# A change to a kernel

A Trainium2 kernel in Tile for eight cores. Each change is traced through the code before it is run; then its result is given, and at the end why.

## The inputs

From the reference program:

~~~python
kernel_name = 'mk_flamingo_gated_d1_seqx_r4_caf075'
~~~

The reference program's inputs, by name, type and shape, before any split over the cores:

~~~text
x: bfloat16 [32, 256, 256]
ctx_768: bfloat16 [32, 77, 192]
g_xattn: bfloat16 [1]
g_ffn: bfloat16 [1]
L0_xattn_Wq: bfloat16 [256, 256]
L0_xattn_bq: bfloat16 [256]
L0_xattn_Wk: bfloat16 [192, 256]
L0_xattn_bk: bfloat16 [256]
L0_xattn_Wv: bfloat16 [192, 256]
L0_xattn_bv: bfloat16 [256]
L0_xattn_W1: bfloat16 [256, 512]
L0_xattn_b1: bfloat16 [512]
L0_xattn_W2: bfloat16 [512, 256]
L0_xattn_b2: bfloat16 [256]
L0_ffn_gate_W: bfloat16 [256, 8]
L0_ffn_gate_b: bfloat16 [8]
L0_ffn_expert_W: bfloat16 [8, 256, 256]
L0_ffn_expert_b: bfloat16 [8, 256]
~~~

## The kernel

This version passes the check below.

~~~python
import numpy as np
import ml_dtypes
from concourse import mybir
import concourse.bass as bass
from concourse.libnrt import PhysicalAddress, get_dma_mask_from_physical, logical_to_physical_core_id
ALL = ("core_a", "core_b", "hbm")
BF = mybir.dt.bfloat16
F32 = mybir.dt.float32
ALU = mybir.AluOpType
ACTF = mybir.ActivationFunctionType
AX = mybir.AxisListType
ET = mybir.EngineType
NB = 4
PEB = (2, 3)
SA4 = True
M = 77
MB0 = 61
ORDER = """
-1.warm@1 0.ln1s 1.c@4 0.ln1r 0.c@7 3.c@6 0.ln1a 0.cev 1.ln1s 1.cev w10 0.tr1@0 0.k@1 0.tr1e 1.k@5 -1.tg1 -1.bq 0.kev^V 1.ln1r 0.q@7 1.kev^V
0.kb 0.ka^G 1.ln1a 0.qe 2.ln1s 1.kb w20 1.tr1@5 1.tr1e 0.mx0@02 1.ka^V 2.c@7 3.cev 0.mr01 1.q@4 2.ln1r 0.mr00 2.cev 0.mx1@52 2.ln1a^G 1.qe
0.mr10 2.k@7 1.v@0 2.kev 0.mr11 -1.tg2 1.mx0@46 3.k@1 0.mc 1.mr00 0.mT@2 3.kev 0.v@3 2.kb 0.mTe -1.b1 1.vev 3.kb^V 0.sA@41 3.ln1s 2.ka 0.vev
2.tr1@0 -1.tg 0.xA1 1.mr01 0.sB@3 2.tr1e^V 3.ka 0.xA0 1.mx1@61 0.vm -1.b2 2.q@0 1.mr10 0.xB 3.ln1r 1.mr11 2.xb 0.av@45 2.qe 1.mc 3.ln1a 0.xb
1.mT@7 0.rz 2.mx1@02 1.mTe^V 3.tr1@6 2.mr10 2.v@7 3.xb 3.tr1e 0.norm 1.sB@4 2.vev 2.mr11 1.xb 2.mx0@05 1.xB 0.w10@7 2.mr01 0.w11@2 2.vm 0.h0
-1.w2 1.sA@53 0.h1^V 1.vm 3.q@7 1.xA0 2.mr00 0.w2@2 3.qe^V 1.xA1 2.mc 3.mx0@05 0.ln2s 2.mT@3 1.av@47 3.mr00 0.ln2r 2.mTe 3.mr01 1.rz 2.sB@0
0.ln2a 2.xB w21 3.mx1@53 1.norm 0.tr2@1 3.mr11 1.w11@0 0.tr2e 3.mr10 0.g@7 1.h1 1.w10@1 0.g1 2.sA@35 1.h0 0.g3 0.g2 2.xA0 1.w2@7 3.mc 0.g4
2.xA1 3.mT@3 1.ln2s 0.cT@0 2.av@46 0.cTe 3.mTe^V 0.cb1 1.ln2r 3.v@3 1.ln2a 2.rz w20 1.tr2@1 2.norm 3.sB@5 1.tr2e 0.cb2 3.vev^V 3.xB 2.w11@4
1.g@1 2.w10@3 2.h1 1.g1 3.vm^V 2.h0 3.sA@50 1.g3 1.g2 2.w2@4 3.xA1 0.X0 0.X1^G 1.g4 3.xA0 0.e10 3.av@01 2.ln2s 0.X2^G 0.X3 2.ln2r 1.cT@3
0.e01 3.rz 1.cTe^V 0.e11 2.ln2a 1.cb1 0.e00 3.norm 2.tr2@0 0.e03 2.tr2e^V 3.w10@5 2.g@6 3.w11@0 3.h0 1.cb2 2.g1 0.e13 2.g3 2.g2 3.h1 0.e02
0.e12 2.g4 3.w2@03 0.y1 0.gat 1.X3^G 1.X2 2.cB1@6 3.ln2s 2.cT@1 2.cB0@5 2.cTe 1.e02 2.cS1 1.X1 2.cB2@1 3.ln2r 2.cB3@2 1.X0^G 2.X11 1.e12
2.cS3 3.ln2a 1.e13 2.cS2 1.e03 2.cS0 2.X10 2.X20 3.tr2@6 1.e11 2.X01 2.X21^G 3.tr2e 2.X30 1.e00 3.g@2 2.X31^G 1.e01 3.g1 1.e10 3.g3 3.g2
2.e011 1.y1 2.e111 2.e130 3.g4 1.gat 2.e021 2.e101 2.e131 2.e001 2.e031 2.X00 3.cB0@7 3.cB1@1 2.e020 3.cS1^V 3.cB3@5 2.e010 3.cS3 2.e120
3.cS0^V 2.e110 2.e121 3.X30^G 3.X10 2.e030 3.X31 2.e000 3.X00 2.e100 3.X11 3.cB2@5 3.X01 2.y1 3.e011 3.cT@6 3.e031 3.cS2 2.gat 3.cTe^V
3.e030 3.e001 3.X21 3.e010 3.X20 3.e000 3.e021 3.e020 3.e110 3.y0^V 3.e111 3.e130 3.gat 3.e100 3.e101 3.e120 3.e121 3.e131 3.y1 4.gat
"""
def input_shard_spec():
    return {"x": (ALL, None, None), "ctx_768": (ALL, None, None)}
def _consts():
    p = np.arange(128)
    parts = {}
    parts["ident"] = np.eye(128)
    rep = np.zeros((128, 256))
    for i in range(2):
        rep[np.arange(64), 64 * i + np.arange(64)] = 1.0
    for h in range(8):
        rep[MB0 + np.arange(16), 128 + 16 * h + np.arange(16)] = 1.0
    parts["rep"] = rep
    mA = (((p // 16) % 2)[:, None] == np.arange(2)[None, :]).astype(np.float64)
    parts["mA"] = np.repeat(mA, 64, axis=1)
    mB = (p[:, None] // 16 == np.arange(8)[None, :]).astype(np.float64)
    parts["mB"] = np.repeat(mB, 16, axis=1)
    c = np.arange(256)
    parts["mVA"] = ((c[None, :] // 16) % 2 == p[:, None] // 64).astype(np.float64)
    c = np.arange(128)
    mVB = ((c[None, :] // 16 == p[:, None] // 16) & ((p[:, None] % 16) >= 3)).astype(np.float64)
    parts["mVB"] = mVB
    parts["mVB2"] = mVB
    selA = np.zeros((128, 2, 2, 64))
    selB = np.zeros((128, 2, 8, 16))
    for mt in range(2):
        for j in range(4):
            for i in range(2):
                selA[32 * j + 4 * j + 2 * mt + i, mt, i, :] = -1.0
        for h in range(8):
            selB[4 * (h // 2) + 2 * mt + h % 2, mt, h, :] = -1.0
    parts["selA"] = selA.reshape(128, 256)
    parts["selB"] = selB.reshape(128, 256)
    offs, cols, o = {}, [], 0
    for k, v in parts.items():
        offs[k] = (o, v.shape[1])
        o += v.shape[1]
        cols.append(v)
    return np.concatenate(cols, axis=1).astype(ml_dtypes.bfloat16), offs
class Seg:
    __slots__ = ("name", "eng", "cost", "deps", "fn", "lat", "al", "fr", "b", "succ", "rel", "alt")
class Plan:
    def __init__(self):
        self.segs, self.by = [], {}
    def add(self, b, name, eng, cost, deps, fn, lat=0, al=(), fr=(), rel=0, alt=()):
        s = Seg()
        s.rel, s.alt = rel, alt
        s.b, s.name, s.eng, s.cost, s.fn, s.lat, s.al, s.fr = b, name, eng, cost, fn, lat, al, fr
        s.deps = []
        for d in deps:
            s.deps.append(self.by[d if isinstance(d, tuple) else (b, d)])
        s.succ = []
        for d in s.deps:
            d.succ.append(s)
        self.segs.append(s)
        self.by[(b, name)] = s
def kernel(tc, ins, outs):
    nc = tc.nc
    x, ctx, out = ins["x"], ins["ctx_768"], outs[0]
    cdata, coff = _consts()
    NA = coff["mA"][0]
    cdram = nc.inline_tensor(cdata, name="consts")
    scratch = [nc.dram_tensor(f"combs{b}", [8, 256], BF) for b in range(NB - 1)]
    from contextlib import ExitStack
    with ExitStack() as es:
        wp = es.enter_context(tc.sbuf_pool(name="wp", bufs=1))
        sb = es.enter_context(tc.sbuf_pool(name="sb", bufs=4))
        ps = es.enter_context(tc.psum_pool(name="ps", bufs=1))
        PS = ps.tile([128, 8, 512], F32, name="PS")
        xs = [wp.tile([128, 2, 256], BF, name=f"x{b}") for b in range(NB)]
        ct = wp.tile([M, NB, 256], BF, name="ct")
        cstA = wp.tile([128, NA], BF, name="cstA")
        cstB = wp.tile([128, cdata.shape[1] - NA], BF, name="cstB")
        C = {k: (cstA[:, o:o + n] if o < NA else cstB[:, o - NA:o - NA + n]) for k, (o, n) in coff.items()}
        mV = cstB[:, coff["mVA"][0] - NA:coff["mVA"][0] - NA + 512]
        Wq = wp.tile([128, 2, 256], BF, name="Wq")
        Wkv1 = wp.tile([128, 512], BF, name="Wkv1")
        Wkv2 = wp.tile([65, 512], BF, name="Wkv2")
        W1 = wp.tile([128, 2, 512], BF, name="W1")
        W2 = wp.tile([128, 4, 256], BF, name="W2")
        W2g = wp.tile([128, 4, 256], BF, name="W2g")
        We = wp.tile([128, 8, 2, 256], BF, name="We")
        Wg = wp.tile([128, 2, 8], BF, name="Wg")
        bE = wp.tile([128, 256], BF, name="bE")
        bq = wp.tile([128, 2], BF, name="bq")
        b1 = wp.tile([128, 4], BF, name="b1")
        b2bc = wp.tile([128, 256], BF, name="b2bc")
        b2g = wp.tile([128, 256], F32, name="b2g")
        bgz = wp.tile([128, 8], BF, name="bgz")
        ones = wp.tile([128, 128], BF, name="ones")
        g2 = wp.tile([128, 2], BF, name="g2")
        bqf = wp.tile([128, 2], F32, name="bqf")
        b1f = wp.tile([128, 4], F32, name="b1f")
        tg = wp.tile([128, 2], F32, name="tg")
        hg = wp.tile([128, 1], F32, name="hg")
        eps = wp.tile([128, 1], F32, name="eps")
        one = wp.tile([128, 1], F32, name="one")
        tie = wp.tile([128, 2, 8], F32, name="tie")
        xr = x.rearrange("b (p t) d -> b p t d", t=2)
        nB1 = coff["mVA"][0] - NA
        nc.sync.dma_start(out=xs[0][:], in_=xr[0])
        nc.scalar.dma_start(out=ct[:, :, 0:192], in_=ctx.rearrange("b m d -> m b d"))
        nc.scalar.preload_act_table_set("natural_log_exp_and_others")
        nc.sync.dma_start(out=cstA[:], in_=cdram[:, 0:NA])
        nc.sync.dma_start(out=Wkv1[:, 0:256], in_=ins["L0_xattn_Wk"][0:128])
        nc.sync.dma_start(out=Wq[:], in_=ins["L0_xattn_Wq"].rearrange("(k p) f -> p k f", p=128))
        nc.sync.dma_start(out=Wkv2[0:64, 0:256], in_=ins["L0_xattn_Wk"][128:192])
        nc.sync.dma_start(out=cstB[:, 0:nB1], in_=cdram[:, NA:NA + nB1])
        nc.sync.dma_start(out=xs[1][:], in_=xr[1])
        nc.sync.dma_start(out=Wkv1[:, 256:512], in_=ins["L0_xattn_Wv"][0:128])
        nc.sync.dma_start(out=Wkv2[0:64, 256:512], in_=ins["L0_xattn_Wv"][128:192])
        nc.sync.dma_start(out=cstB[:, nB1:], in_=cdram[:, NA + nB1:])
        nc.sync.dma_start(out=xs[2][:], in_=xr[2])
        nc.sync.dma_start(out=xs[3][:], in_=xr[3])
        nc.sync.dma_start(out=W1[:], in_=ins["L0_xattn_W1"].rearrange("(k p) f -> p k f", p=128))
        nc.sync.dma_start(out=W2[:], in_=ins["L0_xattn_W2"].rearrange("(k p) f -> p k f", p=128))
        nc.sync.dma_start(out=b1[:], in_=ins["L0_xattn_b1"][:].rearrange("(k p) -> p k", p=128))
        nc.sync.dma_start(out=We[:], in_=ins["L0_ffn_expert_W"].rearrange("e (k p) f -> p e k f", p=128))
        nc.gpsimd.dma_start(out=Wkv2[64:65, 0:256], in_=ins["L0_xattn_bk"][0:256].unsqueeze(0))
        nc.gpsimd.dma_start(out=bq[:], in_=ins["L0_xattn_bq"][:].rearrange("(k p) -> p k", p=128))
        nc.gpsimd.dma_start(out=Wkv2[64:65, 256:512], in_=ins["L0_xattn_bv"][0:256].unsqueeze(0))
        wz = wp.tile([128, 512], BF, name="wz")
        nc.vector.memset(ones[:], 1.0)
        nc.vector.memset(wz[:], 0.0)
        nc.vector.memset(eps[:], 1e-5)
        nc.vector.memset(one[:], 1.0)
        for e in range(8):
            nc.gpsimd.memset(tie[:, :, e:e + 1], 1.0 - e * 2.0 ** -22)
        nc.vector.memset(ct[:, :, 192:193], 1.0)
        nc.vector.memset(ct[:, :, 193:256], 0.0)
        nc.vector.memset(bgz[:], 0.0)
        mxs_all = wp.tile([128, NB, 2, 4, 32], BF, name="mxs")
        cmb_all = wp.tile([128, NB, 2, 128], BF, name="cmb")
        nc.vector.memset(mxs_all[:], 0.0)
        nc.vector.memset(cmb_all[:], 0.0)
        nc.vector.memset(bE[:], 0.0)
        nc.gpsimd.dma_start(out=g2[:, 0:1], in_=ins["g_xattn"][0:1].partition_broadcast(128))
        nc.gpsimd.dma_start(out=g2[:, 1:2], in_=ins["g_ffn"][0:1].partition_broadcast(128))
        nc.gpsimd.dma_start(out=b2bc[:], in_=ins["L0_xattn_b2"][0:256].partition_broadcast(128))
        nc.gpsimd.dma_start(out=Wg[:], in_=ins["L0_ffn_gate_W"].rearrange("(k p) f -> p k f", p=128))
        nc.gpsimd.dma_start(out=bgz[0:1, :], in_=ins["L0_ffn_gate_b"][0:8].unsqueeze(0))
        nc.gpsimd.dma_start(out=bE[0:8, :], in_=ins["L0_ffn_expert_b"][:, :])
        mxs = [mxs_all[:, b] for b in range(NB)]
        cmb = [cmb_all[:, b] for b in range(NB)]
        ys = [wp.tile([128, 2, 256], BF, name=f"y{b}") for b in range(NB)]
        lands = [wp.tile([128, 8, 512 if c < NB - 1 else 256], BF, name=f"land{c}") for c in range(NB + 1)]
        cc = es.enter_context(tc.collective(replica_groups=[list(range(8))], shared_outs=[l[:] for l in lands], sems=NB + 1))
        o = out.rearrange("(r b) (p t) d -> b p r (t d)", b=NB, p=128)
        def gather(c):
            b = min(c, NB - 1)
            f = slice(0, 512) if c < NB - 1 else slice(256 * (c - NB + 1), 256 * (c - NB + 2))
            mine = ys[b][:].rearrange("p t d -> p (t d)")[:, f]
            for arm in tc.SwitchCoreId([ET.Pool, ET.SP], n=512):
                rank = arm.logical % 8
                l0 = (arm.logical - rank) % 128
                node = arm.node_id_4
                phys = [logical_to_physical_core_id(l0 + r, node, trn_type="TRN2") for r in range(8)]
                pa = PhysicalAddress.from_phys(phys[0], node_id=node)
                if rank:
                    mask = get_dma_mask_from_physical(phys[rank], phys[0])
                    cc.remote_dma(lands[c][:, rank, :], mine, remote_sem=cc.sems[c],
                                  pid=pa.pnc, routing_id=pa.rid, dma_engine_mask=mask)
                else:
                    cc.wait_entry_barrier(synchronizes=[lands[c][:]])
                    n = sum(bin(get_dma_mask_from_physical(phys[r], phys[0])).count("1") for r in range(1, 8))
                    nc.sync.dma_start(out=o[b, :, 0, f], in_=mine)
                    cc.wait_inc(cc.sems[c], n, acquire=[lands[c][:]])
                    nc.sync.dma_start(out=o[b, :, 1:, f], in_=lands[c][:, 1:, :])
        ident = C["ident"]
        V, A, P, G = nc.vector, nc.scalar, nc.tensor, nc.gpsimd
        U = 131
        plan = Plan()
        BK = {}
        EN = {}
        engs = {"A": nc.scalar, "V": nc.vector, "G": nc.gpsimd}
        ab = wp.tile([128, 2], F32, name="ab")
        ex = wp.tile([128, 2], F32, name="ex")
        sg = wp.tile([128, 2], F32, name="sg")
        gn = wp.tile([128, 2], F32, name="gn")
        def tg1():
            G.tensor_scalar(ab[:], g2[:], 0.0, None, op0=ALU.max)
            G.tensor_scalar(gn[:], g2[:], 0.0, None, op0=ALU.min)
            G.tensor_tensor(ab[:], ab[:], gn[:], op=ALU.subtract)
            G.tensor_scalar(sg[:], g2[:], 0.0, 2.0, op0=ALU.is_ge, op1=ALU.mult)
        def tg2():
            A.activation(ex[:], ab[:], ACTF.Exp, scale=-2.0)
            A.activation(ab[:], ex[:], ACTF.Ln, bias=one[:, 0:1])
            A.activation(ab[:], ab[:], ACTF.Exp, scale=-1.0)
        def tg3():
            G.tensor_scalar(ex[:], ex[:], -1.0, 1.0, op0=ALU.mult, op1=ALU.add)
            G.tensor_tensor(ex[:], ex[:], ab[:], op=ALU.mult)
            G.tensor_scalar(sg[:], sg[:], -1.0, None, op0=ALU.add)
            G.tensor_tensor(tg[:], sg[:], ex[:], op=ALU.mult)
            G.tensor_scalar(hg[:], tg[:, 1:2], 0.5, None, op0=ALU.mult)
        def cvq():
            V.tensor_copy(bqf[:], bq[:])
        def cv1():
            V.tensor_copy(b1f[:], b1[:])
        plan.add(-1, "bq", "V", 70, [], cvq, rel=4300)
        plan.add(-1, "b1", "V", 70, [], cv1, rel=9500)
        def pre_w2():
            V.tensor_scalar(W2g[:], W2[:], tg[:, 0:1], None, op0=ALU.mult)
        def pre_b2():
            G.tensor_scalar(b2g[:], b2bc[:], tg[:, 0:1], None, op0=ALU.mult)
        def warm():
            pw = PS[:, BK[(-1, "pw")], :]
            for _ in range(7):
                P.matmul(pw, ones[:], wz[:], start=True, stop=True)
        plan.add(-1, "warm", "P", 3000, [], warm, al=(("pw", 1),), fr=("pw",), rel=300)
        plan.add(-1, "tg1", "G", 800, [], tg1, rel=5300)
        plan.add(-1, "tg2", "A", 700, ["tg1"], tg2)
        plan.add(-1, "tg", "G", 1000, ["tg2"], tg3)
        plan.add(-1, "b2", "G", 900, ["tg"], pre_b2, rel=7500)
        plan.add(-1, "w2", "V", 400, ["tg"], pre_w2, rel=10000)
        def batch(b):
            T = {}
            def eng(nm):
                return engs[EN.get((b, nm)) or plan.by[(b, nm)].eng]
            def cp(nm, dst, src):
                e = eng(nm)
                (A.copy if e is A else e.tensor_copy)(dst, src)
            def bank(nm):
                return PS[:, BK[(b, nm)], :]
            def halves(nm):
                return bank(nm).rearrange("p (a n) -> p a n", a=2)
            def acc(t):
                return bank("ya%d" % t)[:, 0:256] if b == NB - 1 else halves("ya")[:, t, :]
            def pair(nm):
                return PS[:, BK[(b, nm)]:BK[(b, nm)] + 2, :]
            def add(name, eng, cost, deps, fn, **kw):
                plan.add(b, name, eng, cost, deps, fn, **kw)
            def ln_stats(src, key):
                def f():
                    st = T[key + "st"] = sb.tile([128, 2, 6], F32, name=key + "st")
                    mv = T[key + "mv"] = sb.tile([128, 2, 2], F32, name=key + "mv")
                    for t in range(2):
                        V.bn_stats(st[:, t, :], acc(t) if src else xs[b][:, t, :])
                    for t in range(2):
                        V.bn_aggr(mv[:, t, :], st[:, t, :])
                return f
            def ln_rstd(key):
                def f():
                    rs = T[key + "rs"] = sb.tile([128, 2], F32, name=key + "rs")
                    A.activation(rs[:], T[key + "mv"][:, :, 1], ACTF.Ln, bias=eps[:, 0:1])
                    A.activation(rs[:], rs[:], ACTF.Exp, scale=-0.5)
                return f
            def ln_apply(src, key):
                def f():
                    d = T[key + "n"] = sb.tile([128, 2, 256], BF, name=key + "n")
                    for t in range(2):
                        eng("ln1a" if key == "a" else "ln2a").tensor_scalar(d[:, t, :], acc(t) if src else xs[b][:, t, :], T[key + "mv"][:, t, 0:1], T[key + "rs"][:, t:t + 1],
                                        op0=ALU.subtract, op1=ALU.mult)
                return f
            def tr(key):
                def f():
                    pt = bank(key + "pt").rearrange("p (k t n) -> p k t n", k=2, t=2)
                    for k in range(2):
                        for t in range(2):
                            P.matmul(pt[:, k, t, :], T[key + "n"][:, t, k * 128:(k + 1) * 128], ident, start=True, stop=True)
                return f
            def tr_ev(key):
                def f():
                    d = T[key + "T"] = sb.tile([128, 2, 256], BF, name=key + "T")
                    cp("tr1e" if key == "a" else "tr2e", d[:], halves(key + "pt"))
                return f
            def c_mm():
                pc = halves("pc")
                for k in range(2):
                    P.matmul(pc[:, k, :], ct[:, b, k * 128:k * 128 + 128], C["rep"][0:M, :], start=True, stop=True)
            def c_ev():
                T["c"] = sb.tile([128, 2, 256], BF, name="c")
                cp("cev", T["c"][:], halves("pc"))
            def k_mm():
                pk = bank("pk")[:, 0:160].rearrange("p (a n) -> p a n", a=2)
                c = T["c"]
                for mt in range(2):
                    s = slice(mt * 128, mt * 128 + 128)
                    P.matmul(pk[:, mt, :], Wkv1[:, s], c[:, 0, 64:144], start=True, stop=False)
                    P.matmul(pk[:, mt, :], Wkv2[:, s], c[0:65, 1, 64:144], start=False, stop=True)
            def k_ev():
                T["ks"] = sb.tile([128, 2, 80], BF, name="ks")
                cp("kev", T["ks"][:], bank("pk")[:, 0:160].rearrange("p (a n) -> p a n", a=2))
            def v_mm():
                pv = halves("pv")
                c = T["c"]
                for i in range(2):
                    s = slice(i * 128, i * 128 + 128)
                    P.matmul(pv[:, i, :], c[:, 0, s], Wkv1[:, 256:512], start=True, stop=False)
                    P.matmul(pv[:, i, :], c[0:65, 1, s], Wkv2[:, 256:512], start=False, stop=True)
            def v_ev():
                T["vs"] = sb.tile([128, 512], BF, name="vs")
                cp("vev", T["vs"][:], bank("pv"))
            en = "V" if b == 0 else "G"
            mA = C["mA"].rearrange("p (h m) -> p h m", h=2).unsqueeze(1).to_broadcast([128, 2, 2, 64])
            mB = C["mB"].rearrange("p (h m) -> p h m", h=8).unsqueeze(1).to_broadcast([128, 2, 8, 16])
            def ka():
                T["KA"] = sb.tile([128, 2, 2, 64], BF, name="KA")
                eng("ka").tensor_tensor(T["KA"][:], T["ks"][:, :, 0:64].unsqueeze(2).to_broadcast([128, 2, 2, 64]), mA, op=ALU.mult)
            def kb():
                T["KB"] = sb.tile([128, 2, 8, 16], BF, name="KB")
                eng("kb").tensor_tensor(T["KB"][:], T["ks"][:, :, 64:80].unsqueeze(2).to_broadcast([128, 2, 8, 16]), mB, op=ALU.mult)
            def vmask():
                T["V"] = sb.tile([128, 512], BF, name="V")
                eng("vm").tensor_tensor(T["V"][:], T["vs"][:], mV, op=ALU.mult)
            def q_mm():
                pq = halves("pq")
                for mt in range(2):
                    for k in range(2):
                        P.matmul(pq[:, mt, :], Wq[:, k, mt * 128:mt * 128 + 128], T["aT"][:, k, :], start=(k == 0), stop=(k == 1))
            def q_ev():
                T["qT"] = sb.tile([128, 2, 256], BF, name="qT")
                for mt in range(2):
                    if eng("qe") is A:
                        A.activation(T["qT"][:, mt, :], halves("pq")[:, mt, :], ACTF.Identity, bias=bqf[:, mt:mt + 1])
                    else:
                        V.tensor_scalar(T["qT"][:, mt, :], halves("pq")[:, mt, :], bqf[:, mt:mt + 1], None, op0=ALU.add)
            def mx_mm(t):
                def f():
                    for part in range(2):
                        for mt in range(2):
                            for j in range(4):
                                r = slice(32 * j, 32 * j + 32)
                                o = pair("pm%d%d" % (t, j // 2))[:, j % 2, 154 * mt:154 * mt + 154].rearrange("p (h m) -> p h m", h=2)
                                q = T["qT"][r, mt, t * 128:t * 128 + 128]
                                if part == 0:
                                    P.matmul(o[:, :, 0:64], q, T["KA"][r, mt], start=True, stop=True)
                                else:
                                    P.matmul(o[:, :, 64:M], q, T["KB"][r, mt, 2 * j:2 * j + 2, 3:16], start=True, stop=True)
                return f
            def mx_red(t, p):
                def f():
                    if "mx" not in T:
                        T["mx"] = sb.tile([128, 2, 16], BF, name="mx")
                    V.tensor_reduce(T["mx"][:, t, 8 * p:8 * p + 8].rearrange("p (g h) -> p g h", g=2),
                                    pair("pm%d%d" % (t, p))[:, :, 0:4 * M].rearrange("p g (h m) -> p g h m", m=M), axis=AX.X, op=ALU.max)
                return f
            def mx_cp():
                V.tensor_copy(mxs[b][:, :, :, 0:16], T["mx"][:].unsqueeze(2).to_broadcast([128, 2, 4, 16]))
            def mT_mm():
                pT = bank("pT")[:, 0:256].rearrange("p (t n) -> p t n", t=2)
                for t in range(2):
                    P.matmul(pT[:, t, :], mxs[b][:, t].rearrange("p a b -> p (a b)"), ident, start=True, stop=True)
            def mT_ev():
                T["mT"] = sb.tile([128, 256], BF, name="mT")
                cp("mTe", T["mT"][:], bank("pT")[:, 0:256])
            def sB_mm():
                pb = halves("pb")
                for mt in range(2):
                    P.matmul(pb[:, mt, :], T["KB"][:, mt].rearrange("p h m -> p (h m)"), T["qT"][:, mt, :], start=True, stop=False)
                    P.matmul(pb[:, mt, :], C["selB"][:, mt * 128:mt * 128 + 128], T["mT"][:], start=False, stop=True)
            def sB_ev():
                T["PB"] = sb.tile([128, 2, 256], BF, name="PB")
                A.activation(T["PB"][:], halves("pb"), ACTF.Exp, scale=0.25)
            def sA_mm(js):
                def f():
                    for mt in range(2):
                        for sel in range(2):
                            for j in js:
                                r = slice(32 * j, 32 * j + 32)
                                o = pair("pa%d" % (j // 2))[:, j % 2, mt * 256:mt * 256 + 256]
                                if sel:
                                    P.matmul(o, C["selA"][r, mt * 128:mt * 128 + 128], T["mT"][r, :], start=False, stop=True)
                                else:
                                    P.matmul(o, T["KA"][r, mt].rearrange("p h m -> p (h m)"),
                                             T["qT"][r, mt, :], start=True, stop=False)
                return f
            def sA_ev(jp):
                def f():
                    if "PA" not in T:
                        T["PA"] = sb.tile([128, 4, 512], BF, name="PA", bufs=3)
                    A.activation(T["PA"][:, 2 * jp:2 * jp + 2, :], pair("pa%d" % jp), ACTF.Exp, scale=0.25)
                return f
            def av():
                pz, po = halves("pz"), halves("po")
                pairs = ((pz, C["mVA"], C["mVB"], 0), (po, T["V"][:, 0:256], T["V"][:, 256:512], 128))
                for dst, _, lB, st in pairs:
                    for mt in range(2):
                        P.matmul(dst[:, mt, :], lB[:, mt * st:mt * st + 128], T["PB"][:, mt, :], start=(mt == 0), stop=False,
                                 skip_group_check=True)
                for dst, lA, _, _ in pairs:
                    for mt in range(2):
                        for j in range(4):
                            c = mt * 128 + 32 * j
                            P.matmul(dst[32 * j:32 * j + 32, mt, :], lA[:, c:c + 32], T["PA"][:, j, mt * 256:mt * 256 + 256],
                                     start=False, stop=(mt == 1), skip_group_check=True)
            def rz():
                T["rz"] = sb.tile([128, 2, 256], F32, name="rz", bufs=3)
                A.activation(T["rz"][:], halves("pz"), ACTF.Ln)
                A.activation(T["rz"][:], T["rz"][:], ACTF.Exp, scale=-1.0)
            def norm():
                T["oT"] = sb.tile([128, 2, 256], BF, name="oT")
                V.tensor_tensor(T["oT"][:], halves("po"), T["rz"][:], op=ALU.mult)
            def w1_mm(h):
                def f():
                    ph = halves("ph%d" % h)
                    for i in range(2):
                        mt = 2 * h + i
                        for k in range(2):
                            P.matmul(ph[:, i, :], W1[:, k, mt * 128:mt * 128 + 128], T["oT"][:, k, :], start=(k == 0), stop=(k == 1))
                return f
            def w1_ev(h):
                def f():
                    if "hT" not in T:
                        T["hT"] = sb.tile([128, 4, 256], BF, name="hT", bufs=3)
                    for i in range(2):
                        mt = 2 * h + i
                        if eng("h%d" % h) is A:
                            A.activation(T["hT"][:, mt, :], halves("ph%d" % h)[:, i, :], ACTF.Relu, bias=b1f[:, mt:mt + 1])
                        else:
                            V.tensor_scalar(T["hT"][:, mt, :], halves("ph%d" % h)[:, i, :], b1f[:, mt:mt + 1], 0.0, op0=ALU.add, op1=ALU.max)
                return f
            def xbf():
                T["xb"] = sb.tile([128, 2, 256], BF, name="xb")
                eng("xb").tensor_tensor(T["xb"][:], xs[b][:], b2g[:].unsqueeze(1).to_broadcast([128, 2, 256]), op=ALU.add)
            def w2_mm():
                for t in range(2):
                    P.matmul(acc(t), ident, T["xb"][:, t, :], start=(t == 0 or b == NB - 1), stop=False, skip_group_check=True)
                for t in range(2):
                    for k in range(4):
                        P.matmul(acc(t), T["hT"][:, k, t * 128:t * 128 + 128], W2g[:, k, :], start=False, stop=(k == 3),
                                 skip_group_check=True)
            def g_mm():
                pg = bank("pg")[:, 0:16].rearrange("p (t e) -> p t e", t=2)
                for t in range(2):
                    for k in range(2):
                        P.matmul(pg[:, t, :], T["eT"][:, k, t * 128:t * 128 + 128], Wg[:, k, :], start=(k == 0), stop=False)
                    P.matmul(pg[:, t, :], ones[:], bgz[:], start=False, stop=True)
            def g1():
                S = T["S"] = sb.tile([128, 2, 2, 8], F32, name="gs")
                V.scalar_tensor_tensor(S[:, :, 0, :], bank("pg")[:, 0:16].rearrange("p (t e) -> p t e", t=2), 1e-4, tie[:],
                                       op0=ALU.max, op1=ALU.mult)
                for t in range(2):
                    V.max(S[:, t, 1, :], S[:, t, 0, :])
                d = T["d"] = sb.tile([128, 2, 16], F32, name="gd")
                V.tensor_tensor(d[:], S[:].rearrange("p t s e -> p t (s e)"), S[:, :, 1, 0:1].to_broadcast([128, 2, 16]),
                                op=ALU.subtract)
            def g2f():
                e = T["e"] = sb.tile([128, 2, 16], F32, name="ge")
                A.activation(e[:], T["d"][:], ACTF.Exp)
            def g3():
                rk = T["rk"] = sb.tile([128, 2, 8], F32, name="grk")
                eng("g3").tensor_tensor(rk[:], T["S"][:, :, 0, :], T["S"][:, :, 1, 1:2].to_broadcast([128, 2, 8]), op=ALU.is_ge)
            def g4():
                w = sb.tile([128, 2, 16], F32, name="gw")
                w2 = sb.tile([128, 2, 8], F32, name="gw2")
                z = sb.tile([128, 2], F32, name="gz")
                V.tensor_reduce(z[:], T["e"][:, :, 0:8], axis=AX.X, op=ALU.add)
                V.scalar_tensor_tensor(w[:], z[:].unsqueeze(2).to_broadcast([128, 2, 16]), 0.1, T["e"][:], op0=ALU.mult, op1=ALU.max)
                tot = sb.tile([128, 2], F32, name="gt")
                V.tensor_tensor(tot[:], w[:, :, 8], w[:, :, 9], op=ALU.add)
                V.scalar_tensor_tensor(w2[:], w[:, :, 0:8], hg[:, 0:1], T["rk"][:], op0=ALU.mult, op1=ALU.mult)
                V.reciprocal(tot[:], tot[:])
                V.tensor_tensor(cmb[b][:, :, 0:8], w2[:], tot[:].unsqueeze(2).to_broadcast([128, 2, 8]), op=ALU.mult)
            def cT_mm():
                for t in range(2):
                    P.matmul(bank("pcT")[:, t * 128:t * 128 + 128], cmb[b][:, t, :], ident, start=True, stop=True)
            def cT_ev():
                T["cT"] = sb.tile([128, 256], BF, name="cT")
                cp("cTe", T["cT"][:], bank("pcT")[:, 0:256])
            def cb1():
                nc.sync.dma_start(out=scratch[b][:, :], in_=T["cT"][0:8, :])
            def cb2():
                T["cb"] = sb.tile([128, 8, 256], BF, name="cb", bufs=2)
                nc.sync.dma_start(out=T["cb"][:], in_=scratch[b][:, :].partition_broadcast(128))
            def cB(u):
                def f():
                    for e in range(2):
                        for t in range(2):
                            P.matmul(halves("cB%d" % u)[:, e, t * 128:t * 128 + 128],
                                     cmb[b][:, t, 2 * u + e:2 * u + e + 1].to_broadcast([128, 128]), ident, start=True, stop=True)
                return f
            def cS(u):
                def f():
                    T["cS%d" % u] = sb.tile([128, 2, 256], BF, name="cS%d" % u, bufs=2)
                    cp("cS%d" % u, T["cS%d" % u][:], halves("cB%d" % u))
                return f
            def Xu(u, k):
                def f():
                    X = T["X%d%d" % (u, k)] = sb.tile([128, 2, 256], BF, name="X%d%d" % (u, k), bufs=1)
                    eng("X%d%d" % (u, k)).tensor_tensor(X[:], T["eT"][:, k, :].unsqueeze(1).to_broadcast([128, 2, 256]), T["cS%d" % u][:],
                                                        op=ALU.mult)
                return f
            def eu_mm(t, u, k):
                def f():
                    if u == 0 and k == 0:
                        P.matmul(acc(t), T["cT"][:, t * 128:t * 128 + 128], bE[:], start=False, stop=False, skip_group_check=True)
                    for e in range(2):
                        P.matmul(acc(t), T["X%d%d" % (u, k)][:, e, t * 128:t * 128 + 128], We[:, 2 * u + e, k, :], start=False,
                                 stop=(u == 3 and k == 1 and e == 1), skip_group_check=True)
                return f
            def X(q):
                def f():
                    h, k = q // 2, q % 2
                    X = T["X%d" % q] = sb.tile([128, 4, 256], BF, name="X%d" % q, bufs=2)
                    eng("X%d" % q).tensor_tensor(X[:], T["eT"][:, k, :].unsqueeze(1).to_broadcast([128, 4, 256]),
                                                 T["cb"][:, 4 * h:4 * h + 4], op=ALU.mult)
                return f
            def e_mm(t, q):
                def f():
                    h, k = q // 2, q % 2
                    if q == 0:
                        P.matmul(acc(t), T["cT"][:, t * 128:t * 128 + 128], bE[:], start=False, stop=False,
                                 skip_group_check=True)
                    for e in range(4):
                        P.matmul(acc(t), T["X%d" % q][:, e, t * 128:t * 128 + 128], We[:, 4 * h + e, k, :], start=False,
                                 stop=(q == 3 and e == 3), skip_group_check=True)
                return f
            def y_ev():
                cp("y1", ys[b][:], halves("ya"))
            def yt_ev(t):
                def f():
                    cp("y%d" % t, ys[b][:, t, :], acc(t))
                return f
            add("ln1s", "V", 870, [], ln_stats(None, "a"), rel=(2300, 4500, 6500, 7000)[b])
            add("c", "P", 2 * U, [], c_mm, al=(("pc", 1),), rel=3300)
            add("cev", "A", 480, ["c"], c_ev, fr=("pc",), alt=(("V", 600),))
            add("k", "P", 200, ["cev"], k_mm, al=(("pk", 1),), rel=4200)
            add("kev", "A", 185, ["k"], k_ev, fr=("pk",), alt=(("V", 235),))
            add("v", "P", 4 * U, ["cev"], v_mm, al=(("pv", 1),), rel=6000)
            add("vev", "A", 480, ["v"], v_ev, fr=("pv",), alt=(("V", 600),))
            add("ln1r", "A", 430, ["ln1s"], ln_rstd("a"))
            add("ka", en, 200 if b == 0 else 625, ["kev"], ka, alt=(("G", 625) if b == 0 else ("V", 200),))
            add("kb", en, 200 if b == 0 else 625, ["kev"], kb, alt=(("G", 625) if b == 0 else ("V", 200),))
            add("vm", en, 335 if b == 0 else 1105, ["vev"], vmask, alt=(("G", 1105) if b == 0 else ("V", 335),))
            add("ln1a", "V", 512, ["ln1r"], ln_apply(None, "a"), alt=(("G", 2380),))
            add("tr1", "P", 264, ["ln1a"], tr("a"), al=(("apt", 1),))
            add("tr1e", "A", 480, ["tr1"], tr_ev("a"), fr=("apt",), alt=(("V", 600),))
            add("q", "P", 4 * U, ["tr1e"], q_mm, al=(("pq", 1),), rel=4000)
            add("qe", "A", 716, ["q", (-1, "bq")], q_ev, fr=("pq",), alt=(("V", 780),))
            for t in range(2):
                add("mx%d" % t, "P", 190, ["qe", "ka", "kb"], mx_mm(t), al=(("pm%d0" % t, 2), ("pm%d1" % t, 2)))
                for p in range(2):
                    add("mr%d%d" % (t, p), "V", 706, ["mx%d" % t], mx_red(t, p), fr=("pm%d%d" % (t, p),))
            add("mc", "V", 102, ["mr00", "mr01", "mr10", "mr11"], mx_cp)
            add("mT", "P", 130, ["mc"], mT_mm, al=(("pT", 1),))
            add("mTe", "A", 264, ["mT"], mT_ev, fr=("pT",), alt=(("V", 331),))
            if SA4:
                add("sA", "P", 4 * U, ["mTe", "qe", "ka"], sA_mm((0, 1, 2, 3)), al=(("pa0", 2), ("pa1", 2)))
                add("xA0", "A", 910, ["sA"], sA_ev(0), fr=("pa0",))
                add("xA1", "A", 910, ["sA"], sA_ev(1), fr=("pa1",))
            else:
                add("sA0", "P", 4 * U + 109, ["mTe", "qe", "ka"], sA_mm((0, 1)), al=(("pa0", 2),))
                add("xA0", "A", 910, ["sA0"], sA_ev(0), fr=("pa0",))
                add("sA1", "P", 4 * U + 109, ["mTe"], sA_mm((2, 3)), al=(("pa1", 2),))
                add("xA1", "A", 910, ["sA1"], sA_ev(1), fr=("pa1",))
            add("sB", "P", 4 * U, ["mTe", "kb"], sB_mm, al=(("pb", 1),))
            add("xB", "A", 480, ["sB"], sB_ev, fr=("pb",))
            add("av", "P", 1160, ["xA0", "xA1", "xB", "vm"], av, al=(("pz", 1), ("po", 1)))
            add("rz", "A", 1130, ["av"], rz, fr=("pz",))
            add("norm", "V", 602, ["rz"], norm, fr=("po",))
            for h in range(2):
                add("w1%d" % h, "P", 4 * U, ["norm"], w1_mm(h), al=(("ph%d" % h, 1),), rel=9000)
                add("h%d" % h, "A", 716, ["w1%d" % h, (-1, "b1")], w1_ev(h), fr=("ph%d" % h,), alt=(("V", 780),))
            add("xb", "G", 1105, [(-1, "b2")], xbf, alt=(("V", 600),))
            add("w2", "P", 10 * U, ["h0", "h1", "xb", (-1, "w2")], w2_mm, al=(("ya0", 1), ("ya1", 1)) if b == NB - 1 else (("ya", 1),))
            add("ln2s", "V", 870, ["w2"], ln_stats("x1", "e"))
            add("ln2r", "A", 430, ["ln2s"], ln_rstd("e"))
            add("ln2a", "V", 900, ["ln2r"], ln_apply("x1", "e"))
            add("tr2", "P", 264, ["ln2a"], tr("e"), al=(("ept", 1),))
            add("tr2e", "A", 480, ["tr2"], tr_ev("e"), fr=("ept",), alt=(("V", 600),))
            add("g", "P", 140, ["tr2e"], g_mm, al=(("pg", 1),))
            add("g1", "V", 600, ["g"], g1, fr=("pg",))
            add("g2", "A", 125, ["g1"], g2f)
            add("g3", "V", 75, ["g1"], g3, alt=(("G", 170),))
            add("g4", "V", 1100, ["g2", "g3"], g4)
            add("cT", "P", 120, ["g4"], cT_mm, al=(("pcT", 1),))
            add("cTe", "A", 264, ["cT"], cT_ev, fr=("pcT",), alt=(("V", 331),))
            if b in PEB:
                es = {0: [], 1: []}
                for u in range(4):
                    add("cB%d" % u, "P", 270, ["g4"], cB(u), al=(("cB%d" % u, 1),))
                    add("cS%d" % u, "A", 480, ["cB%d" % u], cS(u), fr=("cB%d" % u,), alt=(("V", 600),))
                    for k in range(2):
                        add("X%d%d" % (u, k), "V", 335, ["cS%d" % u, "tr2e"], Xu(u, k), alt=(("G", 1110),))
                        for t in range(2):
                            z = u == 0 and k == 0
                            add("e%d%d%d" % (t, u, k), "P", (3 if z else 2) * U, ["X%d%d" % (u, k)] + (["cTe"] if z else []), eu_mm(t, u, k),
                                rel=11000)
                            es[t].append("e%d%d%d" % (t, u, k))
            else:
                add("cb1", "S", 380, ["cTe"], cb1, lat=2200)
                add("cb2", "S", 380, ["cb1"], cb2, lat=2300)
                for q in (3, 0, 1, 2):
                    add("X%d" % q, "V", 602, ["cb2"], X(q), alt=(("G", 2075),))
                es = {0: [], 1: []}
                for q in range(4):
                    for t in range(2):
                        add("e%d%d" % (t, q), "P", (5 if q == 0 else 4) * U, ["X%d" % q] + (["cTe"] if q == 0 else []), e_mm(t, q), rel=11000)
                        es[t].append("e%d%d" % (t, q))
            if b == NB - 1:
                for t in range(2):
                    add("y%d" % t, "A", 264, es[t], yt_ev(t), fr=("ya%d" % t,), alt=(("V", 331),))
            else:
                add("y1", "A", 480, es[0] + es[1], y_ev, fr=("ya",), alt=(("V", 600),))
        for b in range(NB):
            batch(b)
        for c in range(NB + 1):
            plan.add(c, "gat", "S", 100, [], (lambda c=c: gather(c)))
        with tc.manual_schedule(engines={ET.PE, ET.Activation, ET.DVE, ET.Pool, ET.SP}):
            for w in ORDER.split():
                if w[0] == "w":
                    for _ in range(int(w[1])):
                        P.matmul(PS[:, int(w[2]), 0:256], ones[:], wz[:, 0:256], start=True, stop=True)
                    continue
                w, _, alt = w.partition("^")
                w, _, banks = w.partition("@")
                b, name = w.split(".")
                seg = plan.by[(int(b), name)]
                for (nm, _), k in zip(seg.al, banks):
                    BK[(int(b), nm)] = int(k)
                if alt:
                    EN[(int(b), name)] = alt
                seg.fn()
~~~

## The check

Each version is built for the chip and then run in the instruction-level simulator with its race detector on. The run must end, and the outputs must be finite and agree with the reference within bounds. A version can fail by a data race, a semaphore race, a deadlock, NaN or inf, wrong values, a read of memory that it has not written, or a refusal by the build. The simulator fills memory that was never written with NaN and refuses most reads of bytes that still belong to an earlier tile. Tile gives a tile its slot at its first write; tiles of one tag take their slots in the order in which the code first writes them, while other ready work may be reordered; a deadlock over slots is found when the kernel is built. The race detector takes semaphore waits and drains, with what follows from them, as order. Queue order serves between TensorE's matmuls and transposes, except in the row-tile case below; on another engine it does not order a compute instruction's write after an earlier compute instruction's read, whatever the distance. It also counts as data races, when nothing orders them, two engines on one PSUM bank and 32-partition quadrant, reads included; two matmuls from different row tiles of one tiling mode into one bank and quadrant; and two Pool instructions in which different Q7 cores both read or both write the same 16 partitions, the cores being counted from each operand's start partition. A wait on an engine's compute instruction covers its earlier compute instructions. Most reads of SBUF or PSUM bytes last written under another tensor's name are refused, padding included.

## Change 1, to the kernel above

~~~diff
--- before.py
+++ after.py
@@ -11,26 +11,26 @@
 AX = mybir.AxisListType
 ET = mybir.EngineType
 NB = 4
-PEB = (2, 3)
+PEB = (3,)
 SA4 = True
 M = 77
 MB0 = 61
 ORDER = """
--1.warm@1 0.ln1s 1.c@4 0.ln1r 0.c@7 3.c@6 0.ln1a 0.cev 1.ln1s 1.cev w10 0.tr1@0 0.k@1 0.tr1e 1.k@5 -1.tg1 -1.bq 0.kev^V 1.ln1r 0.q@7 1.kev^V
-0.kb 0.ka^G 1.ln1a 0.qe 2.ln1s 1.kb w20 1.tr1@5 1.tr1e 0.mx0@02 1.ka^V 2.c@7 3.cev 0.mr01 1.q@4 2.ln1r 0.mr00 2.cev 0.mx1@52 2.ln1a^G 1.qe
-0.mr10 2.k@7 1.v@0 2.kev 0.mr11 -1.tg2 1.mx0@46 3.k@1 0.mc 1.mr00 0.mT@2 3.kev 0.v@3 2.kb 0.mTe -1.b1 1.vev 3.kb^V 0.sA@41 3.ln1s 2.ka 0.vev
-2.tr1@0 -1.tg 0.xA1 1.mr01 0.sB@3 2.tr1e^V 3.ka 0.xA0 1.mx1@61 0.vm -1.b2 2.q@0 1.mr10 0.xB 3.ln1r 1.mr11 2.xb 0.av@45 2.qe 1.mc 3.ln1a 0.xb
-1.mT@7 0.rz 2.mx1@02 1.mTe^V 3.tr1@6 2.mr10 2.v@7 3.xb 3.tr1e 0.norm 1.sB@4 2.vev 2.mr11 1.xb 2.mx0@05 1.xB 0.w10@7 2.mr01 0.w11@2 2.vm 0.h0
--1.w2 1.sA@53 0.h1^V 1.vm 3.q@7 1.xA0 2.mr00 0.w2@2 3.qe^V 1.xA1 2.mc 3.mx0@05 0.ln2s 2.mT@3 1.av@47 3.mr00 0.ln2r 2.mTe 3.mr01 1.rz 2.sB@0
-0.ln2a 2.xB w21 3.mx1@53 1.norm 0.tr2@1 3.mr11 1.w11@0 0.tr2e 3.mr10 0.g@7 1.h1 1.w10@1 0.g1 2.sA@35 1.h0 0.g3 0.g2 2.xA0 1.w2@7 3.mc 0.g4
-2.xA1 3.mT@3 1.ln2s 0.cT@0 2.av@46 0.cTe 3.mTe^V 0.cb1 1.ln2r 3.v@3 1.ln2a 2.rz w20 1.tr2@1 2.norm 3.sB@5 1.tr2e 0.cb2 3.vev^V 3.xB 2.w11@4
-1.g@1 2.w10@3 2.h1 1.g1 3.vm^V 2.h0 3.sA@50 1.g3 1.g2 2.w2@4 3.xA1 0.X0 0.X1^G 1.g4 3.xA0 0.e10 3.av@01 2.ln2s 0.X2^G 0.X3 2.ln2r 1.cT@3
-0.e01 3.rz 1.cTe^V 0.e11 2.ln2a 1.cb1 0.e00 3.norm 2.tr2@0 0.e03 2.tr2e^V 3.w10@5 2.g@6 3.w11@0 3.h0 1.cb2 2.g1 0.e13 2.g3 2.g2 3.h1 0.e02
-0.e12 2.g4 3.w2@03 0.y1 0.gat 1.X3^G 1.X2 2.cB1@6 3.ln2s 2.cT@1 2.cB0@5 2.cTe 1.e02 2.cS1 1.X1 2.cB2@1 3.ln2r 2.cB3@2 1.X0^G 2.X11 1.e12
-2.cS3 3.ln2a 1.e13 2.cS2 1.e03 2.cS0 2.X10 2.X20 3.tr2@6 1.e11 2.X01 2.X21^G 3.tr2e 2.X30 1.e00 3.g@2 2.X31^G 1.e01 3.g1 1.e10 3.g3 3.g2
-2.e011 1.y1 2.e111 2.e130 3.g4 1.gat 2.e021 2.e101 2.e131 2.e001 2.e031 2.X00 3.cB0@7 3.cB1@1 2.e020 3.cS1^V 3.cB3@5 2.e010 3.cS3 2.e120
-3.cS0^V 2.e110 2.e121 3.X30^G 3.X10 2.e030 3.X31 2.e000 3.X00 2.e100 3.X11 3.cB2@5 3.X01 2.y1 3.e011 3.cT@6 3.e031 3.cS2 2.gat 3.cTe^V
-3.e030 3.e001 3.X21 3.e010 3.X20 3.e000 3.e021 3.e020 3.e110 3.y0^V 3.e111 3.e130 3.gat 3.e100 3.e101 3.e120 3.e121 3.e131 3.y1 4.gat
+-1.warm@1 0.ln1s 0.c@3 0.ln1r 1.c@1 0.ln1a 1.cev -1.bq 1.ln1s 0.cev 0.tr1@6 2.c@0 0.tr1e 0.k@5 1.k@7 1.ln1r 0.kev^V 0.q@1 1.kev^V 0.ka^G
+1.ln1a 0.v@2 0.qe 1.ka 0.kb 1.tr1@3 2.ln1s -1.tg1 1.tr1e 0.mx0@46 0.vev 0.mr01 1.q@1 1.kb 2.ln1r 0.mr00 2.cev 0.mx1@26 2.ln1a^G 1.qe 0.mr11
+2.v@0 -1.tg2 0.mr10 1.mx0@46 3.c@1 2.vev 0.mc 1.mr00 0.mT@2 2.k@3 -1.tg 0.mTe -1.b1 2.kev 3.ln1s 0.sB@0 3.cev 0.vm^G 0.sA@24 0.xB 1.mr01
+2.tr1@1 0.xA1 -1.w2 1.v@0 -1.b2 2.tr1e^V 0.xA0 2.ka^V 2.kb 1.mx1@64 2.vm^V 2.q@1 1.mr11 2.xb 3.ln1r 0.av@23 2.qe 1.mr10 1.xb 1.vev 1.mc
+3.k@1 3.ln1a 0.rz 2.mx1@64 3.kev^V 1.mT@0 0.xb 2.mr10 3.tr1@1 1.mTe 0.norm 3.tr1e 1.sB@2 3.xb 2.mr11 2.mx0@60 1.xB 0.w11@3 2.mr01 1.vm
+0.w10@2 0.h1 2.mr00 1.sA@40 3.ka 0.h0 2.mc 3.q@3 3.kb^V 1.xA1 0.w2@7 3.qe^V 1.xA0 3.mx0@02 0.ln2s 2.mT@6 1.av@45 2.mTe 3.mr01 0.ln2r 2.sB@6
+3.mr00 1.rz 0.ln2a 2.sA@20 2.xB 1.norm 2.xA0 0.tr2@4 0.tr2e^V 1.w10@6 2.xA1 0.g@5 1.w11@2 0.g1 1.h0 2.av@34 0.g3^G 0.g2 1.h1 0.g4 3.mx1@50
+2.rz 1.w2@2 3.mr11 3.mr10 0.cT@3 3.v@0 1.ln2s 0.cTe 0.cb1 3.vev 2.norm 1.ln2r 3.vm 3.mc w61 2.w11@6 1.ln2a 3.mT@5 2.w10@0 2.h1 3.mTe^V
+1.tr2@1 2.h0^V 0.cb2 3.sA@35 1.tr2e 1.g@1 3.xA0 2.w2@0 1.g1 1.g3 1.g2 3.xA1 1.g4 3.sB@3 0.X1^G 3.xB 2.ln2s w11 1.cT@6 3.av@14 0.X0 2.ln2r
+1.cTe^V 0.e00 0.X3^G 2.ln2a 3.rz 1.cb1 0.e01 0.X2 2.tr2@3 0.e11 2.tr2e^V 0.e02 3.norm 2.g@1 0.e13 1.cb2 2.g1 0.e03 2.g3 2.g2 3.w10@1 2.g4
+3.w11@3 3.h0 0.e12 3.h1^V 2.cT@4 0.e10 2.cTe 1.X1^G 1.X2 2.cb1 3.w2@61 0.y1 1.X3 1.X0 1.e13 3.ln2s 1.e00 1.e03 3.ln2r 2.cb2 0.gat 1.e01
+3.ln2a 1.e10 3.tr2@7 1.e02 3.tr2e 1.e11 2.X0 2.X3^G 1.e12 2.X1 3.g@7 2.e10 1.y1 3.g1 1.gat 2.e11 3.g3 3.g2 2.e00 3.g4 2.e01 2.e13 2.X2
+3.cB1@7 3.cB2@2 3.cS1 3.cT@3 3.cB0@4 2.e12 3.cTe 3.X11 3.cS0 3.X10 2.e03 3.cS2^V 3.X00^G 2.e02 3.X20 3.e011 2.y1 3.cB3@4 3.X21 3.e010 3.X01
+2.gat 3.cS3 3.e020 3.e021 3.e000 3.X30 3.X31 3.e001 3.e030 3.e031 3.e131 3.y0^V 3.e110 3.e121 3.gat 3.e111 3.e100 3.e130 3.e120 3.e101 3.y1
+4.gat
 """
 def input_shard_spec():
     return {"x": (ALL, None, None), "ctx_768": (ALL, None, None)}
@@ -595,7 +595,7 @@
             add("g1", "V", 600, ["g"], g1, fr=("pg",))
             add("g2", "A", 125, ["g1"], g2f)
             add("g3", "V", 75, ["g1"], g3, alt=(("G", 170),))
-            add("g4", "V", 1100, ["g2", "g3"], g4)
+            add("g4", "V", 960, ["g2", "g3"], g4)
             add("cT", "P", 120, ["g4"], cT_mm, al=(("pcT", 1),))
             add("cTe", "A", 264, ["cT"], cT_ev, fr=("pcT",), alt=(("V", 331),))
             if b in PEB:
~~~

### Trace

1. The diff, hunk by hunk.
   - `PEB = (3,)`: batch 2 leaves the `cB`/`cS`/`Xu`/`eu_mm` path and takes `cb1`, `cb2`, `X(q)`, `e_mm`. This touches `scratch[2]` and tags `cb`, `X0`..`X3` (bufs=2), `X00`..`X31` (bufs=1), `cS0`..`cS3` (bufs=2).
   - `ORDER`: new program order, new PSUM banks, new engine choices after `^`, and fillers `w61` and `w11`.
   - `g4` cost 1100 to 960: a `Plan` field.

2. The `g4` cost. The emit loop reads only `seg.al` and `seg.fn`, plus `eng` through `plan.by`. Cost reaches no instruction.

3. Does batch 2 have every object that its new path needs? `scratch = [... for b in range(NB - 1)]` gives indices 0, 1 and 2, each [8, 256]. `cb1` writes `scratch[2]` from `T["cT"][0:8, :]`, which is [8, 256]. `cb2` reads it broadcast to [128, 8, 256] after `2.cb1`, a tracked DRAM dependency through the same named tensor. The names `2.X0`..`2.X3` and `2.e00`..`2.e13` are those that this path adds, and `ORDER` has no `2.cB`, `2.cS` or three-digit `2.e` token. No lookup fails.

4. Rotating slots, now with three users of two-slot tags.
   - `cb`: the third first write is `2.cb2`. It needs batch 0's slot, last read by `0.X1 0.X0 0.X3 0.X2`, all earlier in the text.
   - `X0`: `2.X0` needs `0.e00` and `0.e10`. `0.e10` stands before `2.cT`'s evacuation, well ahead. `2.X3` needs `0.e03 0.e13`; `2.X1` needs `0.e01 0.e11`; `2.X2` needs `0.e02 0.e12`. All come earlier.
   - `PA`, `rz`, `hT` (bufs=3): `3.xA0` follows `0.av`, `3.rz` follows `0.norm`, `3.h0` follows `0.w2`.
   - `X00`..`X31` have one user, batch 3.
   Every wait points backwards in one linear order, so no slot cycle forms. Shapes and bufs are unchanged, so the space does not grow.

5. PSUM, first part: is any bank overwritten before its reader is issued?
   - `0.c@3`, `1.c@1`, `2.c@0`; `1.cev` and `0.cev` free 1 and 3. `0.tr1@6` is read by `0.tr1e`, `0.k@5` and `1.k@7` by their `kev`. `0.q@1` follows `1.cev`. `1.tr1@3` follows `0.cev`.
   - `0.mx0@46` takes 4-7: 5, 6 and 7 have been evacuated. `0.v@2` is read by `0.vev` before `0.mx1@26` takes 2, 3, 6, 7; `0.mr01` freed 6, 7.
   - `1.mx0@46`: `0.mr00` freed 4, 5 and `0.mr11` freed 6, 7. `2.v@0` follows `2.cev`. `3.c@1` follows `1.qe`.
   - `0.mT@2` and `2.k@3` follow `0.mr10`. `0.sB@0` follows `2.vev`. `0.sA@24` takes 2-5 after `0.mTe`, `2.kev` and `1.mr00`.
   - `1.v@0` follows `0.xB`; `1.mx1@64` follows `1.mr01` and `0.xA1`; `0.av@23` follows `0.xA0`; `2.mx1@64` follows `1.mr11 1.mr10`.

6. PSUM, middle.
   - `1.mT@0` follows `1.vev`; `1.sB@2` follows `0.rz`; `2.mx0@60` takes 6, 7, 0, 1 after `2.mr10`, `1.mTe`, `3.tr1e`.
   - `0.w11@3` follows `0.norm`, `0.w10@2` follows `1.xB`, and `1.sA@40` takes 4, 5, 0, 1 after `2.mr11` and `2.mr01`.
   - `0.w2@7` follows `2.mr00` and holds 7 until `0.y1`. The placements in between are `3.mx0@02` (0-3), `2.mT@6`, `1.av@45`, `2.sB@6`, `2.sA@20` (2, 3, 0, 1), `3.mx1@50` (5, 6, 0, 1), `3.sA@35` (3-6): none touches 7.
   - `1.w2@2` follows `1.h1` and holds 2 until `1.y1`; `3.cB2@2` comes after it.
   - `w61` writes bank 1 after `3.mr11` and before `1.tr2@1`. `w11` writes bank 1 after `1.g1` and before `3.av@14`. Neither covers live data.

7. PSUM, end. `2.w2@0` follows `2.h0^V` and holds 0 until `2.y1`; no later token names bank 0. `3.w2@61` takes 6 after `1.cTe` and 1 after `3.h0`; afterwards only 7, 2, 3 and 4 are named (`3.tr2@7`, `3.g@7`, `3.cB1@7`, `3.cB2@2`, `3.cT@3`, `3.cB0@4`, `3.cB3@4`). `3.cB3@4` follows `3.cS0`; `3.tr2@7` follows `0.y1`. As the Trainium skill's PSUM page says, `first_mm` clears the bits of the whole bank in the quadrants written, so a foreign `start=True` in 7, 2, 0, 6 or 1 would lose partial sums. None occurs.

8. Are the accumulations complete before evacuation? Batch 0: 00, 01, 11, 02, 13, 03, 12, 10. Batch 1: 13, 00, 03, 01, 10, 02, 11, 12. Batch 2: 10, 11, 00, 01, 13, 12, 03, 02. Eight each before `y1`. Batch 3, t=0: 011, 010, 020, 021, 000, 001, 030, 031 before `3.y0`; t=1: 131, 110, 121, 111, 100, 130, 120, 101 before `3.y1`. Each X is written first: `3.X01` precedes `3.e001`, and `3.X30 3.X31` precede `3.e030 3.e031`. `stop` does not affect the sum; the same page states `last_mm` has no observable effect.

9. Could row tiles collide in one bank? In `mx_mm` and `sA_mm`, bank `j % 2` of a pair chosen by `j // 2` gives each j its own bank. Between sets the row tile of a bank does change: bank 6 is j2 in `1.mx0@46` and j0 in `1.mx1@64`. `1.mr01` reads 6, 7 in between, so TensorE waits on VectorE. Bank 0 is j0 in `3.mx0@02` and j2 in `2.sA@20`, with `3.mr00` between. The remaining changes also have an evacuation between.

10. Engine choices. `0.g3^G` is new: `tensor_tensor` with `is_ge` on fp32 SBUF tiles `S`, output `rk` in SBUF. It touches no PSUM, and `tg1` already uses `ALU.is_ge` on that engine. `0.vm^G`, `0.X1^G`, `0.X3^G`, `1.X1^G`, `2.X3^G` and `3.X00^G` are SBUF only. All start at partition 0, so each Q7 core keeps its own 16 partitions. `2.vm^V`, `2.ka^V`, `0.tr2e^V` and `2.h0^V` take the existing VectorE forms.

11. Early operands. `-1.bq` precedes `0.qe`; `-1.b1` precedes `0.h1`; `-1.tg1`, `-1.tg2`, `-1.tg` stand in that order before `-1.w2` and `-1.b2`; these precede `0.w2` and `2.xb`. The four `mr` of each batch precede its `mc`; `vm`, `xA0`, `xA1` and `xB` precede each `av`.

12. Gathers. On rank 0 the SP queue blocks in `cc.wait_inc` inside `0.gat`. Would a later scratch DMA be stuck behind it? `2.cb2` is placed just before `0.gat`, and only gathers follow. Each gather follows its `y`: `3.gat` sends columns 0:256 after `3.y0`, `4.gat` after `3.y1`. Semaphore indices 0..4 are each used once.

13. Weighing. No live bank is overwritten, no slot waits forward, and no sum is short. The riskiest new access is `2.X0`..`2.X3` as third user of a two-slot tag, closed by batch 0's `e` matmuls all preceding `0.y1`. A small remainder lies in `0.g3^G`. The forecast is a pass.

Verdict before the run: it passes the check (chance of passing: 90 in 100).

### Result

The version was refused by the build.

~~~text
AssertionError: tensor_tensor on nc.gpsimd: is_ge with in0 dt.float32, in1 dt.float32 and out dt.float32 has no Pool-engine datapath: with a floating-point out the Pool engine runs only pow, or add, subtract and mult on floating-point inputs (neuron-cc: NCC_IBIR766 "the Pool engine only supports pow/add/subtract/mult for float TensorTensor", or NCC_IXCG966 / NCC_IXCG083 when in0 is a 32- or 64-bit integer); use nc.vector.tensor_tensor
~~~

## Trying a fix

The message refuses a `tensor_tensor` on `nc.gpsimd` with `is_ge`, both inputs and the output float32. Among the `tensor_tensor` calls, only `g3` uses `ALU.is_ge`: it compares `T["S"]` slices and writes `rk`, all `F32`. `eng("g3")` looks in `EN` first, and the new token `0.g3^G` puts `G` there for batch 0. The other three `g3` tokens have no suffix and take `"V"` from `plan.add`, as batch 0 did before. Step 10 argued from `tg1`, but that `is_ge` is a `tensor_scalar`, a different form. The other `tensor_tensor` calls sent to `G` use mult, add or subtract, which the message allows. The repair can put this comparison on VectorE. Dropping the suffix does so; the unused `alt` entry of `g3` reaches no instruction.

~~~diff
--- before.py
+++ after.py
@@ -23,5 +23,5 @@
 3.k@1 3.ln1a 0.rz 2.mx1@64 3.kev^V 1.mT@0 0.xb 2.mr10 3.tr1@1 1.mTe 0.norm 3.tr1e 1.sB@2 3.xb 2.mr11 2.mx0@60 1.xB 0.w11@3 2.mr01 1.vm
 0.w10@2 0.h1 2.mr00 1.sA@40 3.ka 0.h0 2.mc 3.q@3 3.kb^V 1.xA1 0.w2@7 3.qe^V 1.xA0 3.mx0@02 0.ln2s 2.mT@6 1.av@45 2.mTe 3.mr01 0.ln2r 2.sB@6
-3.mr00 1.rz 0.ln2a 2.sA@20 2.xB 1.norm 2.xA0 0.tr2@4 0.tr2e^V 1.w10@6 2.xA1 0.g@5 1.w11@2 0.g1 1.h0 2.av@34 0.g3^G 0.g2 1.h1 0.g4 3.mx1@50
+3.mr00 1.rz 0.ln2a 2.sA@20 2.xB 1.norm 2.xA0 0.tr2@4 0.tr2e^V 1.w10@6 2.xA1 0.g@5 1.w11@2 0.g1 1.h0 2.av@34 0.g3 0.g2 1.h1 0.g4 3.mx1@50
 2.rz 1.w2@2 3.mr11 3.mr10 0.cT@3 3.v@0 1.ln2s 0.cTe 0.cb1 3.vev 2.norm 1.ln2r 3.vm 3.mc w61 2.w11@6 1.ln2a 3.mT@5 2.w10@0 2.h1 3.mTe^V
 1.tr2@1 2.h0^V 0.cb2 3.sA@35 1.tr2e 1.g@1 3.xA0 2.w2@0 1.g1 1.g3 1.g2 3.xA1 1.g4 3.sB@3 0.X1^G 3.xB 2.ln2s w11 1.cT@6 3.av@14 0.X0 2.ln2r
~~~

Batch 0's `g3` now runs on VectorE between `0.g1` and `0.g4`, the form that batches 1 to 3 already use. No tile, bank or slot changes, and no wait points forward. The build stopped at this call, so later tokens are untested; a recount of the banks and of the three users of `cb` and `X0`..`X3` finds no second fault. That untested remainder is the main risk. Chance of passing: 91 in 100.

The patched version passed the check.

The run confirms that, with `0.g3` on VectorE, the build accepts the kernel and the check passes; the patched version was not run on a chip. The patch cures the fault, since the refused instruction is no longer issued. It gives up batch 0's comparison on Pool and keeps the rest of the change. Writing `V.tensor_tensor` inside `g3` would mend it too.

## Why change 1 failed

The deciding rule comes from the build's message: with a floating-point out, Pool's `tensor_tensor` runs only pow, or add, subtract and mult on floating-point inputs. A comparison is outside that list.

Before the change, no token selected the Pool form of `g3`. Its entry `alt=(("G", 170),)` was already there but harmless, because the emission loop takes its local `alt` from the text after `^`.

On a chip. The build refuses this version, so no program exists and nothing reaches a chip.

The trace in hindsight. Step 10 went wrong by carrying the legality of an operation from one instruction to another. It closed `0.g3^G` with "touches no PSUM" and the precedent of `tg1`, without comparing the kinds of instruction.

Step 13 left only "a small remainder" for this place and ranked the slots of `2.X0`..`2.X3` as riskier.

Step 12 is false in one point: `cc.wait_inc` by default executes nothing and does not block SP. The later store that reads `lands[c]` waits for the count. Its conclusion about `2.cb2` is unaffected, since that token precedes `0.gat`.

Step 6 gives its list as the placements made while bank 7 is held, but the list is incomplete: it omits `0.tr2@4`, `0.g@5`, `1.w10@6` and others. None of the omitted tokens names bank 7, so its conclusion stands, and the patched version passed with the same banks.

To carry over. When a schedule change moves an elementwise step to Pool, check the exact triple of instruction, operation and dtypes; `is_ge` accepted in a Pool `tensor_scalar` says nothing about a float32 `tensor_tensor` with `is_ge`.
